# A change to a kernel

A Trainium2 kernel in raw Bass for eight cores. Each change is traced through the code before it is run; then its result is given, and at the end why.

## The inputs

From the reference program:

~~~python
kernel_name = 'mk_recurrent_d1_jaxref_1024_73f9ab'
def setup_inputs(seed: int = 0):
    np.random.seed(seed)
    _w = jnp.asarray
    def _L0_attn_setup():
        import jax, jax.numpy as jnp
        import numpy as np
        BS, L, D, N = (4, 2048, 1024, 16)
        key = jax.random.key(seed)
        ks = jax.random.split(key, 8)
        s = 1.0 / np.sqrt(D)
        x = jax.random.normal(ks[0], (BS, L, D), dtype=jnp.float32)
        W1 = jax.random.uniform(ks[1], (D, D), jnp.float32, -s, s)
        b1 = jax.random.uniform(ks[2], (D,), jnp.float32, -s, s)
        W2 = jax.random.uniform(ks[3], (D, N), jnp.float32, -s, s)
        b2 = jax.random.uniform(ks[4], (N,), jnp.float32, -s, s)
        W3 = jax.random.uniform(ks[5], (D, N), jnp.float32, -s, s)
        b3 = jax.random.uniform(ks[6], (N,), jnp.float32, -s, s)
        A = jax.random.normal(ks[7], (D, N), jnp.float32) * np.sqrt(2.0 / (D + N))
        return {'x': x, 'W1': W1, 'b1': b1, 'W2': W2, 'b2': b2, 'W3': W3, 'b3': b3, 'A': A}
    _L0_attn_in = _L0_attn_setup()
    def _L0_ffn_setup():
        import jax, jax.numpy as jnp
        import numpy as np
        IN_FEATURES = 1024
        ACT_BITS = 4
        def _hadamard(size: int) -> np.ndarray:
            h = np.array([[1.0]], dtype=np.float64)
            while h.shape[0] < size:
                h = np.block([[h, h], [h, -h]])
            return (h / np.sqrt(size)).astype(np.float32)
        def _quantize_activations(x, bits=ACT_BITS):
            pos = 2 ** (bits - 1) - 1
            neg = 2 ** (bits - 1)
            scale = jnp.clip(jnp.max(jnp.abs(jax.lax.stop_gradient(x)), axis=-1, keepdims=True), 1e-05) / pos
            q = jnp.clip(jnp.round(x / scale), -neg, pos) * scale
            return x + jax.lax.stop_gradient(q - x)
        def _ternary_quantize_ste(w):
            scale = jnp.clip(jnp.mean(jnp.abs(jax.lax.stop_gradient(w)), axis=1, keepdims=True), 1e-05)
            n = w / scale
            tern = jnp.where(n > 0.5, 1.0, jnp.where(n < -0.5, -1.0, 0.0))
            q = tern * scale
            return w + jax.lax.stop_gradient(q - w)
        key = jax.random.key(seed)
        k1, k2 = jax.random.split(key)
        x = jax.random.normal(k1, (8, 8192, IN_FEATURES), dtype=jnp.float32)
        bound = 1.0 / np.sqrt(IN_FEATURES)
        weight = jax.random.uniform(k2, (1024, IN_FEATURES), dtype=jnp.float32, minval=-bound, maxval=bound)
        return {'x': x, 'weight': weight}
    _L0_ffn_in = _L0_ffn_setup()
    _d = {
        "L0_attn_x": _L0_attn_in["x"],
        "L0_attn_W1": _L0_attn_in["W1"],
        "L0_attn_b1": _L0_attn_in["b1"],
        "L0_attn_W2": _L0_attn_in["W2"],
        "L0_attn_b2": _L0_attn_in["b2"],
        "L0_attn_W3": _L0_attn_in["W3"],
        "L0_attn_b3": _L0_attn_in["b3"],
        "L0_attn_A": _L0_attn_in["A"],
        "L0_ffn_weight": _L0_ffn_in["weight"],
    }
    _x0 = _d["L0_attn_x"]
    _d["L0_attn_x"] = jax.random.normal(jax.random.fold_in(jax.random.key(seed), 1), (2, 16384, 1024), dtype=_x0.dtype)
    del _x0
    return _d
~~~

## The kernel

This version passes the check below.

~~~python
import numpy as np
import ml_dtypes
from contextlib import ExitStack
import concourse.bass as bass
import concourse.mybir as mybir
from concourse.bass_utils import run_bass_kernel_spmd
F32 = mybir.dt.float32
BF16 = mybir.dt.bfloat16
F16 = mybir.dt.float16
AF = mybir.ActivationFunctionType
ALU = mybir.AluOpType
AX = mybir.AxisListType
NCORES = 8
DM = 1024
TPC = 32768 // NCORES
NT = TPC // 128
KC = 8
F = 2
LAG = 1
C0 = LAG
NX = 12
XL = NX - LAG - 2
NXN = F + 3
NXT = F + 3
NQT = F + LAG + 1
NQD = 4
NP = 4
NS = 8
LT = NT - 1
D_TAIL = NT - 2
TX = 4
TQ = 2
XS = (2, 3)
def _hadamard128_packed():
    h = np.array([[1.0]], dtype=np.float64)
    while h.shape[0] < 128:
        h = np.block([[h, h], [h, -h]])
    return np.ascontiguousarray(np.concatenate([h / 32.0, np.eye(128)], axis=1)).astype(np.float16)
def build_nc(nt=NT):
    nc = bass.Bass("TRN2", target_bir_lowering=False)
    x_hbm = nc.dram_tensor("x", [nt * 128, DM], F32, kind="ExternalInput").ap()
    w1_hbm = nc.dram_tensor("w1", [DM, DM], F32, kind="ExternalInput").ap()
    w23_hbm = nc.dram_tensor("w23", [128, KC * 32], F32, kind="ExternalInput").ap()
    b1_hbm = nc.dram_tensor("b1r", [1, DM], F32, kind="ExternalInput").ap()
    b23_hbm = nc.dram_tensor("b23r", [1, 32], F32, kind="ExternalInput").ap()
    wf_hbm = nc.dram_tensor("wf", [DM, DM], F32, kind="ExternalInput").ap()
    h_hbm = nc.dram_tensor("hpk", [128, 256], F16, kind="ExternalInput").ap()
    out_hbm = nc.dram_tensor("out", [nt * 128, DM], F32, kind="ExternalOutput").ap()
    with ExitStack() as es:
        S = lambda n, sh, dt: es.enter_context(nc.sbuf_tensor(n, sh, dt))
        SEM = lambda n: es.enter_context(nc.semaphore(n))
        W1c = [S(f"W1c{i}", [128, DM], BF16) for i in range(KC)]
        ternT = S("ternT", [128, KC * DM], BF16)
        Hs = S("Hs", [128, 256], F16)
        W23s = S("W23s", [128, KC * 32], BF16)
        b1f = S("b1f", [1, DM], F32)
        b23f = S("b23f", [1, 32], F32)
        ones = S("ones", [1, 128], BF16)
        w1r = S("w1r", [128, DM], BF16)
        c160 = S("c160", [128, 1], F32)
        ceps = S("ceps", [128, 1], F32)
        tgt = [S(f"tgt{i}", [128, DM], BF16) for i in range(2)]
        tlt = [S(f"tlt{i}", [128, DM], BF16) for i in range(2)]
        absum = S("absum", [128, KC], F32)
        sw = S("sw", [128, KC], F32)
        nsw = S("nsw", [128, KC], F32)
        swh = S("swh", [128, KC], F32)
        nswh = S("nswh", [128, KC], F32)
        wfx = [S(f"wfx{i}", [128, DM], F32) for i in range(2)]
        xb = [S(f"xb{i}", [128, DM], F32) for i in range(NX)]
        st6 = [S(f"st6_{i}", [128, 12], F32) for i in range(2)]
        mv = [S(f"mv{i}", [128, 2], F32) for i in range(4)]
        lnv = [S(f"lnv{i}", [128, 1], F32) for i in range(2)]
        rs = [S(f"rs{i}", [128, 1], F32) for i in range(4)]
        nm = [S(f"nm{i}", [128, 1], F32) for i in range(4)]
        xn = [S(f"xn{i}", [128, DM], F16) for i in range(NXN)]
        xnT = [S(f"xnT{i}", [128, DM], F16) for i in range(NXT)]
        uv = S("uv", [128, DM], F16)
        uw = S("uw", [128, DM], F16)
        wq = [S(f"wq{i}", [128, DM], F16) for i in range(2)]
        mx = S("mx", [128, 1], F32)
        nsa = [S(f"nsa{i}", [128, 1], F32) for i in range(NS)]
        ninv = [S(f"ninv{i}", [128, 1], F32) for i in range(2)]
        cw = S("cw", [128, 16], F32)
        bc = S("bc", [128, 16], F32)
        dot = [S(f"dot{i}", [128, 1], F32) for i in range(2)]
        ncc = [S(f"ncc{i}", [128, 1], F32) for i in range(NS)]
        xqm = [S(f"xqm{i}", [128, DM], BF16) for i in range(2)]
        xqb = [S(f"xqb{i}", [128, DM], BF16) for i in range(2)]
        xqT = [S(f"xqT{i}", [128, DM], BF16) for i in range(NQT)]
        ez = S("ez", [128, DM], F32)
        delta = [S(f"delta{i}", [128, DM], F16) for i in range(2)]
        qd = [S(f"qd{i}", [128, DM], F16) for i in range(NQD)]
        eo = S("eo", [128, DM], F32)
        lo = S("lo", [128, DM], F32)
        sg = [S(f"sg{i}", [128, DM], F16) for i in range(2)]
        p = [S(f"p{i}", [128, DM], F32) for i in range(NP)]
        wfst = [p[0], p[1], p[2], p[3], eo, lo, wfx[0], wfx[1]]
        psZ = es.enter_context(nc.psum_tensor("psZ", [128, DM], F32))
        psH = es.enter_context(nc.psum_tensor("psH", [128, DM], F32))
        psO = [es.enter_context(nc.psum_tensor(f"psO{i}", [128, DM], F32)) for i in range(2)]
        sHS = SEM("sHS"); sW23 = SEM("sW23"); sB1 = SEM("sB1"); sB23 = SEM("sB23")
        sW1 = [SEM(f"sW1_{i}") for i in range(KC)]
        sWF = [SEM(f"sWF_{i}") for i in range(KC)]
        sX = [SEM(f"sX_{i}") for i in range(NX)]
        sXS = {t: SEM(f"sXS_{t}") for t in XS}
        sXNT = [SEM(f"sXNT_{i}") for i in range(NXT)]
        sXQT = [SEM(f"sXQT_{i}") for i in range(NQT)]
        sST = [SEM(f"sST_{i}") for i in range(NP)]
        sSE = [SEM(f"sSE_{i}") for i in range(3)]
        pZ = SEM("pZ"); pO = SEM("pO"); pB = SEM("pB"); pH = SEM("pH"); pT = SEM("pT"); pX = SEM("pX"); pQ = SEM("pQ")
        pR23 = SEM("pR23"); pR1 = SEM("pR1")
        aXN = SEM("aXN"); aLV = SEM("aLV"); aRS = SEM("aRS"); aEZ = SEM("aEZ"); aLZ = SEM("aLZ"); aR1 = SEM("aR1")
        aRD = SEM("aRD"); aSH = SEM("aSH"); aEO = SEM("aEO"); aLO = SEM("aLO"); aSG = SEM("aSG"); aAB = SEM("aAB"); aTE = SEM("aTE"); aXT = SEM("aXT"); aQT = SEM("aQT")
        vK = SEM("vK"); vONE = SEM("vONE"); vSR1 = SEM("vSR1"); vSR23 = SEM("vSR23"); vCW = SEM("vCW"); vDOT = SEM("vDOT"); vU = SEM("vU"); vV = SEM("vV"); vW = SEM("vW"); vP = SEM("vP")
        vQ = SEM("vQ"); vQS = SEM("vQS"); vMX = SEM("vMX"); vNS = SEM("vNS"); vNI = SEM("vNI"); vNC = SEM("vNC")
        vST = SEM("vST"); vMV = SEM("vMV"); vNM = SEM("vNM"); vD = SEM("vD")
        vSW = SEM("vSW"); vTG = SEM("vTG")
        gD = SEM("gD"); gON = SEM("gON"); gXN = SEM("gXN"); gB1 = SEM("gB1"); gB23 = SEM("gB23")
        W23s3 = W23s[:].rearrange("p (c n) -> p c n", c=KC)
        ternT3 = ternT[:].rearrange("p (c n) -> p c n", c=KC)
        T3 = lambda b: b[:].rearrange("p (c n) -> p c n", c=KC)
        def wait_x(eng, t):
            if t in XS:
                eng.wait_ge(sXS[t], 16)
            else:
                eng.wait_ge(sX[t % NX], 16 * len([u for u in range(t % NX, t + 1, NX) if u not in XS]))
        def wait_xnt(eng, t):
            if t < TX:
                eng.wait_ge(aXT, t + 1)
            else:
                eng.wait_ge(sXNT[t % NXT], 16 * len([u for u in range(TX, t + 1) if u % NXT == t % NXT]))
        def wait_xqt(eng, t):
            if t < TQ:
                eng.wait_ge(aQT, t + 1)
            else:
                eng.wait_ge(sXQT[t % NQT], 16 * len([u for u in range(TQ, t + 1) if u % NQT == t % NQT]))
        block = es.enter_context(nc.Block())
        @block.sync
        def _(sp):
            def load(t):
                if t >= NX:
                    if t - NX < D_TAIL:
                        sp.wait_ge(gD, t - NX + 1)
                sp.dma_start(out=xb[t % NX][:], in_=x_hbm[t * 128:(t + 1) * 128, :]).then_inc(sX[t % NX], 16)
            load(0)
            load(1)
            sp.dma_start(out=Hs[:], in_=h_hbm[:]).then_inc(sHS, 16)
            sp.dma_start(out=b23f[:], in_=b23_hbm[:]).then_inc(sB23, 16)
            sp.dma_start(out=b1f[:], in_=b1_hbm[:]).then_inc(sB1, 16)
            for t in range(4, C0 + XL):
                sp.wait_ge(sWF[min(KC - 1, t + 1)], 16)
                load(t)
            def turn_xn(t):
                sp.wait_ge(gXN, t - TX + 1)
                if t >= NXT:
                    sp.wait_ge(pZ, t - NXT + 1)
                sp.dma_start(out=T3(xnT[t % NXT]), in_=T3(xn[t % NXN]), transpose=True).then_inc(sXNT[t % NXT], 16)
            turn_xn(TX)
            for c in range(C0, nt):
                t = c + F - 1
                if TQ <= t < nt:
                    sp.wait_ge(aSH, t + 1)
                    if t >= NQT:
                        sp.wait_ge(pO, 2 * (t - NQT) + 2)
                    sp.dma_start(out=T3(xqT[t % NQT]), in_=T3(xqb[t % 2]),
                                 transpose=True).then_inc(sXQT[t % NQT], 16)
                if c + XL < nt:
                    load(c + XL)
                if c + F + 2 < nt:
                    turn_xn(c + F + 2)
            sp.wait_ge(vD, 1)
            sp.dma_start(out=out_hbm[D_TAIL * 128:(D_TAIL + 1) * 128, :], in_=p[D_TAIL % NP][:]).then_inc(sSE[0], 16)
            for h in range(2):
                sp.wait_ge(vD, LT - D_TAIL + h + 1)
                sp.dma_start(out=out_hbm[LT * 128:(LT + 1) * 128, h * 512:(h + 1) * 512],
                             in_=p[LT % NP][:, h * 512:(h + 1) * 512]).then_inc(sSE[1 + h], 16)
            for s in sSE:
                sp.wait_ge(s, 16)
        @block.tensor
        def _(pe):
            def z1_first():
                wait_xnt(pe, 0)
                pe.wait_ge(vDOT, 1)
                for ic in range(KC):
                    if ic == 0:
                        pe.wait_ge(gB1, 1)
                    else:
                        pe.wait_ge(vSR1, ic + 1)
                    for h in range(2):
                        last = pe.matmul(psZ[:, h * 512:(h + 1) * 512], xnT[0][:, ic * 128:(ic + 1) * 128],
                                         W1c[ic][:, h * 512:(h + 1) * 512], start=(ic == 0), stop=(ic == KC - 1))
                last.then_inc(pZ, 1)
            def z1(t, h):
                if h == 0:
                    wait_xnt(pe, t)
                else:
                    pe.wait_ge(vDOT, t + 1)
                for ic in range(KC):
                    last = pe.matmul(psZ[:, h * 512:(h + 1) * 512], xnT[t % NXT][:, ic * 128:(ic + 1) * 128],
                                     W1c[ic][:, h * 512:(h + 1) * 512], start=(ic == 0), stop=(ic == KC - 1))
                if h == 1:
                    last.then_inc(pZ, 1)
            def o3(t, h):
                o = psO[t % 2]
                if h == 0:
                    if t == 0:
                        pe.wait_ge(aTE, KC)
                        pe.wait_ge(aXT, TX)
                    wait_xqt(pe, t)
                    if t >= 2:
                        pe.wait_ge(vP, t - 1)
                for ic in range(KC):
                    last = pe.matmul(o[:, h * 512:(h + 1) * 512], xqT[t % NQT][:, ic * 128:(ic + 1) * 128],
                                     ternT[:, ic * DM + h * 512:ic * DM + (h + 1) * 512],
                                     start=(ic == 0), stop=(ic == KC - 1))
                last.then_inc(pO, 1)
            def bcm(t):
                wait_xnt(pe, t)
                pe.wait_ge(gON, t + 1)
                if t == 0:
                    pe.wait_ge(gB23, 1)
                else:
                    pe.wait_ge(aEZ, t)
                for ic in range(KC):
                    last = pe.matmul(psZ[:, 512:544], xnT[t % NXT][:, ic * 128:(ic + 1) * 128],
                                     W23s[:, ic * 32:(ic + 1) * 32], start=(ic == 0), stop=(ic == KC - 1))
                last.then_inc(pB, 1)
            def xh(t):
                pe.wait_ge(vW, t + 1)
                if t >= 1:
                    pe.wait_ge(aRD, t)
                for a in range(KC):
                    sl = slice(a * 128, (a + 1) * 128)
                    last = pe.matmul(psH[:, sl], wq[t % 2][:, sl], Hs[:, 0:128], start=True, stop=True)
                last.then_inc(pH, 1)
            def turn(oc, b):
                pe.wait_ge(vTG, 2 * oc + 2)
                for ic in range(KC):
                    sl = slice(ic * 128, (ic + 1) * 128)
                    pe.matmul(psO[b][:, sl], tgt[oc % 2][:, sl], Hs[:, 128:256], start=True, stop=False)
                    last = pe.matmul(psO[b][:, sl], tlt[oc % 2][:, sl], Hs[:, 128:256], start=False, stop=True)
                last.then_inc(pT, 1)
            def turn_x(t, b):
                pe.wait_ge(aXN, t + 1)
                for ic in range(KC):
                    sl = slice(ic * 128, (ic + 1) * 128)
                    last = pe.matmul(psO[b][:, sl], xn[t % NXN][:, sl], Hs[:, 128:256], start=True, stop=True)
                last.then_inc(pX, 1)
            def turn_q(t, b):
                pe.wait_ge(aSH, t + 1)
                for ic in range(KC):
                    sl = slice(ic * 128, (ic + 1) * 128)
                    last = pe.matmul(psO[b][:, sl], xqb[t % 2][:, sl], Hs[:, 128:256], start=True, stop=True)
                last.then_inc(pQ, 1)
            def spread_w23():
                pe.wait_ge(sW23, 16)
                pe.wait_ge(aR1, 1)
                pe.matmul(psZ[:, 0:32], ones[:], W23s[0:1, 0:32], start=True, stop=True).then_inc(pR23, 1)
            def spread_w1():
                pe.wait_ge(vONE, 1)
                pe.wait_ge(sW1[0], 16)
                for h in range(2):
                    last = pe.matmul(psZ[:, h * 512:(h + 1) * 512], ones[:], W1c[0][0:1, h * 512:(h + 1) * 512],
                                     start=True, stop=True)
                last.then_inc(pR1, 1)
            pe.wait_ge(sHS, 16)
            turn_x(0, 0)
            spread_w1()
            spread_w23()
            xh(0)
            bcm(0)
            turn_x(1, 1)
            pe.wait_ge(aXT, 1)
            turn_x(2, 0)
            pe.wait_ge(aXT, 2)
            turn(0, 1)
            pe.wait_ge(aXT, 3)
            turn(1, 0)
            pe.wait_ge(aTE, 1)
            turn_q(0, 1)
            pe.wait_ge(aTE, 2)
            turn(2, 0)
            pe.wait_ge(aQT, 1)
            turn(3, 1)
            xh(1)
            z1_first()
            pe.wait_ge(aTE, 3)
            turn_x(3, 0)
            pe.wait_ge(aTE, 4)
            turn_q(1, 1)
            xh(2)
            pe.wait_ge(aXT, 4)
            turn(4, 0)
            bcm(1)
            pe.wait_ge(aQT, 2)
            turn(5, 1)
            pe.wait_ge(aTE, 5)
            turn(6, 0)
            pe.wait_ge(aTE, 6)
            turn(7, 1)
            z1(1, 0)
            z1(1, 1)
            for c in range(C0, nt + LAG):
                if C0 < c < LT - 1:
                    z1(c, 0)
                    z1(c, 1)
                o3(c - LAG, 0)
                if c + 1 < LT:
                    bcm(c + 1)
                elif c == LT:
                    bcm(LT)
                o3(c - LAG, 1)
                if c + F < nt:
                    xh(c + F)
                if LT - 1 <= c < nt:
                    z1(c, 0)
                    z1(c, 1)
        @block.scalar
        def _(ac):
            ac.preload_act_table_set("natural_log_exp_and_others")
            def rstd(t):
                if t == 0:
                    ac.wait_ge(vK, 2)
                ac.wait_ge(vMV, t + 1)
                ac.activation(lnv[t % 2][:], mv[t % 4][:, 1:2], AF.Ln, bias=ceps[:]).then_inc(aLV, 1)
                ac.wait_ge(aLV, t + 1)
                ac.activation(rs[t % 4][:], lnv[t % 2][:], AF.Exp, scale=-0.5).then_inc(aRS, 1)
            def normal(t):
                ac.wait_ge(vNM, t + 1)
                ac.activation(xn[t % NXN][:], xb[t % NX][:], AF.Identity,
                              bias=nm[t % 4][:], scale=rs[t % 4][:]).then_inc(aXN, 1)
            def evac_x(t, b):
                ac.wait_ge(pX, t + 1)
                ac.activation(xnT[t % NXT][:], psO[b][:], AF.Copy).then_inc(aXT, 1)
            def evac_q(t, b):
                ac.wait_ge(pQ, t + 1)
                ac.activation(xqT[t % NQT][:], psO[b][:], AF.Copy).then_inc(aQT, 1)
            def evac_w1r():
                ac.wait_ge(pR1, 1)
                ac.activation(w1r[:], psZ[:], AF.Copy).then_inc(aR1, 1)
            def round_q(t):
                ac.wait_ge(vNI, t + 1)
                if t >= 2:
                    ac.wait_ge(aSH, t - 1)
                ac.activation(xqm[t % 2][:], psH[:], AF.Identity, scale=ninv[t % 2][:],
                              bias=c160[:]).then_inc(aRD, 1)
            def shift(t):
                ac.wait_ge(aRD, t + 1)
                if TQ <= t - 2:
                    wait_xqt(ac, t - 2)
                elif t >= 2:
                    ac.wait_ge(pQ, t - 1)
                ac.activation(xqb[t % 2][:], xqm[t % 2][:], AF.Copy, scale=-1.0, bias=160.0).then_inc(aSH, 1)
            def exp_z(t):
                ac.wait_ge(pZ, t + 1)
                ac.activation(ez[:], psZ[:], AF.Exp).then_inc(aEZ, 1)
            def softplus(t):
                ac.wait_ge(aEZ, t + 1)
                if t >= 2:
                    ac.wait_ge(vQ, t - 1)
                ac.activation(delta[t % 2][:], ez[:], AF.Ln, bias=1.0).then_inc(aLZ, 1)
            def gate(t):
                ac.wait_ge(pO, 2 * t + 2)
                ac.activation(eo[:], psO[t % 2][:], AF.Exp, scale=nsa[t % NS][:]).then_inc(aEO, 1)
                ac.wait_ge(aEO, t + 1)
                ac.activation(lo[:], eo[:], AF.Ln, bias=1.0).then_inc(aLO, 1)
                ac.wait_ge(aLO, t + 1)
                if t >= 2:
                    ac.wait_ge(vQS, t - 1)
                ac.activation(sg[t % 2][:], lo[:], AF.Exp, scale=-1.0).then_inc(aSG, 1)
            def gate_half(t, h):
                sl = slice(h * 512, (h + 1) * 512)
                ac.wait_ge(pO, 2 * t + h + 1)
                ac.activation(eo[:, sl], psO[t % 2][:, sl], AF.Exp, scale=nsa[t % NS][:]).then_inc(aEO, 1)
                ac.wait_ge(aEO, t + h + 1)
                ac.activation(lo[:, sl], eo[:, sl], AF.Ln, bias=1.0).then_inc(aLO, 1)
                ac.wait_ge(aLO, t + h + 1)
                if h == 0:
                    ac.wait_ge(vQS, t - 1)
                ac.activation(sg[t % 2][:, sl], lo[:, sl], AF.Exp, scale=-1.0).then_inc(aSG, 1)
            def rowabs(oc):
                ac.wait_ge(sWF[oc], 16)
                if oc >= 2:
                    ac.wait_ge(aAB, oc - 1)
                ac.activation(sg[oc % 2][:], wfst[oc][:], AF.Abs, accum_out=absum[:, oc:oc + 1]).then_inc(aAB, 1)
            def evac_t(oc, b):
                ac.wait_ge(pT, oc + 1)
                ac.activation(ternT3[:, :, oc * 128:(oc + 1) * 128], T3(psO[b]),
                              AF.Copy).then_inc(aTE, 1)
            rstd(0)
            normal(0)
            rstd(1)
            evac_x(0, 0)
            evac_w1r()
            rowabs(0)
            rstd(2)
            normal(1)
            rowabs(1)
            normal(2)
            evac_x(1, 1)
            rowabs(2)
            evac_x(2, 0)
            round_q(0)
            rowabs(3)
            evac_t(0, 1)
            shift(0)
            rowabs(4)
            evac_t(1, 0)
            evac_q(0, 1)
            evac_t(2, 0)
            rstd(3)
            evac_t(3, 1)
            normal(3)
            rowabs(5)
            round_q(1)
            rowabs(6)
            shift(1)
            rowabs(7)
            exp_z(0)
            evac_x(3, 0)
            evac_q(1, 1)
            softplus(0)
            evac_t(4, 0)
            evac_t(5, 1)
            evac_t(6, 0)
            rstd(4)
            evac_t(7, 1)
            rstd(5)
            for c in range(C0, nt + LAG):
                if c + F - 1 < nt:
                    round_q(c + F - 1)
                if LT - 1 <= c < nt:
                    gate(c - LAG)
                if c < nt:
                    exp_z(c)
                if c + F - 1 < nt:
                    shift(c + F - 1)
                if c < nt:
                    softplus(c)
                if c + F + 3 < nt:
                    rstd(c + F + 3)
                if c - LAG == LT:
                    gate_half(LT, 0)
                    gate_half(LT, 1)
                elif c < LT - 1:
                    gate(c - LAG)
        @block.vector
        def _(dv):
            dv.memset(c160[:], 160.0).then_inc(vK, 1)
            dv.memset(ceps[:], 1e-5).then_inc(vK, 1)
            dv.memset(ones[:], 1.0).then_inc(vONE, 1)
            def stats(t):
                wait_x(dv, t)
                for half in range(2):
                    dv.bn_stats(st6[t % 2][:, 6 * half:6 * half + 6],
                                xb[t % NX][:, 512 * half:512 * half + 512]).then_inc(vST, 1)
            def aggr(t):
                dv.wait_ge(vST, 2 * t + 2)
                dv.bn_aggr(mv[t % 4][:], st6[t % 2][:]).then_inc(vMV, 1)
            def negmean(t):
                dv.wait_ge(aRS, t + 1)
                dv.tensor_scalar(nm[t % 4][:], mv[t % 4][:, 0:1], rs[t % 4][:], -1.0,
                                 ALU.mult, ALU.mult).then_inc(vNM, 1)
            def sums4(t):
                xT = xnT[t % NXT]
                wait_xnt(dv, t)
                dv.tensor_tensor(uv[:, 0:512], xT[:, 0:512], xT[:, 512:DM], ALU.add)
                dv.tensor_tensor(uv[:, 512:DM], xT[:, 0:512], xT[:, 512:DM], ALU.subtract).then_inc(vU, 1)
            def sums2(t):
                u3 = uv[:].rearrange("p (a b n) -> p a b n", a=2, b=2)
                w3 = uw[:].rearrange("p (a b n) -> p a b n", a=2, b=2)
                dv.wait_ge(vU, t + 1)
                dv.tensor_tensor(w3[:, :, 0, :], u3[:, :, 0, :], u3[:, :, 1, :], ALU.add)
                dv.tensor_tensor(w3[:, :, 1, :], u3[:, :, 0, :], u3[:, :, 1, :], ALU.subtract).then_inc(vV, 1)
            def sums1(t):
                u3 = uw[:].rearrange("p (a b n) -> p a b n", a=4, b=2)
                w3 = wq[t % 2][:].rearrange("p (a b n) -> p a b n", a=4, b=2)
                dv.wait_ge(vV, t + 1)
                if t >= 2:
                    dv.wait_ge(pH, t - 1)
                dv.tensor_tensor(w3[:, :, 0, :], u3[:, :, 0, :], u3[:, :, 1, :], ALU.add)
                dv.tensor_tensor(w3[:, :, 1, :], u3[:, :, 0, :], u3[:, :, 1, :], ALU.subtract).then_inc(vW, 1)
            def butterfly(t):
                sums4(t)
                sums2(t)
                sums1(t)
            def absmax(t):
                dv.wait_ge(pH, t + 1)
                dv.tensor_reduce(mx[:], psH[:], AX.X, ALU.max, apply_absolute_value=True).then_inc(vMX, 1)
                dv.wait_ge(vMX, t + 1)
                dv.tensor_scalar(nsa[t % NS][:], mx[:], 1e-5, -1.0 / 7.0, ALU.max, ALU.mult).then_inc(vNS, 1)
                dv.wait_ge(vNS, t + 1)
                dv.reciprocal(ninv[t % 2][:], nsa[t % NS][:]).then_inc(vNI, 1)
            def bcdot(t):
                dv.wait_ge(pB, t + 1)
                dv.tensor_copy(cw[:], psZ[:, 528:544]).then_inc(vCW, 1)
                dv.wait_ge(vCW, t + 1)
                dv.scalar_tensor_tensor(bc[:], psZ[:, 512:528], 1.0, cw[:], ALU.mult, ALU.mult,
                                        accum_out=dot[t % 2][:]).then_inc(vDOT, 1)
            def negscale(t):
                dv.wait_ge(vDOT, t + 1)
                dv.tensor_scalar(ncc[t % NS][:], dot[t % 2][:], nsa[t % NS][:], None,
                                 ALU.mult).then_inc(vNC, 1)
            def times_delta(t):
                dv.wait_ge(aLZ, t + 1)
                dv.tensor_tensor(qd[t % NQD][:], xn[t % NXN][:], delta[t % 2][:], ALU.mult).then_inc(vQ, 1)
            def times_gate(t):
                dv.wait_ge(aSG, t + 1)
                dv.wait_ge(vQ, t + 1)
                dv.tensor_tensor(qd[t % NQD][:], qd[t % NQD][:], sg[t % 2][:], ALU.mult).then_inc(vQS, 1)
            def product(t):
                dv.wait_ge(vQS, t + 1)
                dv.wait_ge(vNC, t + 1)
                if t >= NP:
                    dv.wait_ge(sST[t % NP], 16 * (t // NP))
                dv.scalar_tensor_tensor(p[t % NP][:], psO[t % 2][:], ncc[t % NS][:], qd[t % NQD][:],
                                        ALU.mult, ALU.mult).then_inc(vP, 1)
                if t >= D_TAIL:
                    dv.wait_ge(vP, t + 1)
                    dv.tensor_tensor(p[t % NP][:], xb[t % NX][:], p[t % NP][:], ALU.subtract).then_inc(vD, 1)
            def end_half(t, h):
                sl = slice(h * 512, (h + 1) * 512)
                dv.wait_ge(aSG, t + h + 1)
                dv.wait_ge(vQ, t + 1)
                dv.tensor_tensor(qd[t % NQD][:, sl], qd[t % NQD][:, sl], sg[t % 2][:, sl], ALU.mult).then_inc(vQS, 1)
                dv.wait_ge(vQS, t + h + 1)
                if h == 0:
                    dv.wait_ge(sST[t % NP], 16 * (t // NP))
                dv.scalar_tensor_tensor(p[t % NP][:, sl], psO[t % 2][:, sl], ncc[t % NS][:], qd[t % NQD][:, sl],
                                        ALU.mult, ALU.mult).then_inc(vP, 1)
                dv.wait_ge(vP, t + h + 1)
                dv.tensor_tensor(p[t % NP][:, sl], xb[t % NX][:, sl], p[t % NP][:, sl], ALU.subtract).then_inc(vD, 1)
            def less_row0(ic):
                if ic == 0:
                    dv.wait_ge(aR1, 1)
                dv.wait_ge(sW1[ic], 16)
                dv.tensor_tensor(W1c[ic][:], W1c[ic][:], w1r[:], ALU.subtract).then_inc(vSR1, 1)
            def less_row0_23():
                dv.wait_ge(pR23, 1)
                dv.tensor_tensor(W23s3, W23s3, psZ[:, 0:32].unsqueeze(1).broadcast_to([128, KC, 32]),
                                 ALU.subtract).then_inc(vSR23, 1)
            def scales(a, b):
                dv.wait_ge(aAB, b)
                dv.tensor_scalar(swh[:, a:b], absum[:, a:b], 0.5 / DM, 0.5e-5, ALU.mult, ALU.max)
                dv.tensor_scalar(sw[:, a:b], absum[:, a:b], 1.0 / DM, 1e-5, ALU.mult, ALU.max)
                dv.tensor_scalar(nswh[:, a:b], absum[:, a:b], -0.5 / DM, -0.5e-5, ALU.mult, ALU.min)
                dv.tensor_scalar(nsw[:, a:b], absum[:, a:b], -1.0 / DM, -1e-5, ALU.mult, ALU.min).then_inc(vSW, 1)
                dv.wait_ge(vSW, b // 2)
            def prep(oc):
                w = wfst[oc]
                if oc >= 2:
                    dv.wait_ge(pT, oc - 1)
                dv.tensor_scalar(tgt[oc % 2][:], w[:], swh[:, oc:oc + 1], sw[:, oc:oc + 1],
                                 ALU.is_gt, ALU.mult).then_inc(vTG, 1)
                dv.tensor_scalar(tlt[oc % 2][:], w[:], nswh[:, oc:oc + 1], nsw[:, oc:oc + 1],
                                 ALU.is_lt, ALU.mult).then_inc(vTG, 1)
            stats(0)
            aggr(0)
            negmean(0)
            stats(1)
            aggr(1)
            stats(2)
            negmean(1)
            aggr(2)
            butterfly(0)
            less_row0_23()
            negmean(2)
            less_row0(0)
            absmax(0)
            scales(0, 2)
            less_row0(1)
            prep(0)
            less_row0(2)
            prep(1)
            stats(3)
            scales(2, 4)
            less_row0(3)
            prep(2)
            less_row0(4)
            prep(3)
            less_row0(5)
            aggr(3)
            bcdot(0)
            butterfly(1)
            less_row0(6)
            negmean(3)
            less_row0(7)
            absmax(1)
            butterfly(2)
            scales(4, 6)
            negscale(0)
            prep(4)
            scales(6, 8)
            prep(5)
            stats(4)
            prep(6)
            bcdot(1)
            prep(7)
            aggr(4)
            stats(5)
            aggr(5)
            stats(6)
            aggr(6)
            for c in range(C0, nt + LAG + 1):
                if C0 < c < LT:
                    bcdot(c)
                if c + F - 1 < nt:
                    absmax(c + F - 1)
                if c + F < nt:
                    sums4(c + F)
                if 0 <= c - 1 < LT - 1:
                    times_delta(c - 1)
                if c + F < nt:
                    sums2(c + F)
                if 0 <= c - 1 - LAG < LT:
                    times_gate(c - 1 - LAG)
                if c + F < nt:
                    sums1(c + F)
                if 0 <= c - 1 - LAG < LT:
                    product(c - 1 - LAG)
                if c == LT:
                    bcdot(c)
                if LT - 1 <= c - 1 < nt:
                    times_delta(c - 1)
                if c - 1 - LAG == LT:
                    end_half(LT, 0)
                    end_half(LT, 1)
                if c + F + 4 < nt:
                    stats(c + F + 4)
                if c < nt:
                    negscale(c)
                if c + F + 4 < nt:
                    aggr(c + F + 4)
        @block.gpsimd
        def _(g):
            def load_w1(ic):
                g.dma_start(out=W1c[ic][:], in_=w1_hbm[ic * 128:(ic + 1) * 128, :]).then_inc(sW1[ic], 16)
            def load_wf(oc):
                g.dma_start(out=wfst[oc][:], in_=wf_hbm[oc * 128:(oc + 1) * 128, :]).then_inc(sWF[oc], 16)
            def load_xs(t):
                g.dma_start(out=xb[t][:], in_=x_hbm[t * 128:(t + 1) * 128, :]).then_inc(sXS[t], 16)
            load_xs(2)
            load_w1(0)
            load_wf(0)
            g.dma_start(out=W23s[:], in_=w23_hbm[:]).then_inc(sW23, 16)
            load_xs(3)
            load_wf(1)
            load_w1(1)
            load_wf(2)
            load_w1(2)
            load_wf(3)
            load_w1(3)
            load_wf(4)
            load_w1(4)
            load_w1(5)
            load_w1(6)
            load_w1(7)
            load_wf(5)
            load_wf(6)
            load_wf(7)
            g.wait_ge(vSR23, 1)
            g.wait_ge(sB23, 16)
            g.tensor_copy(W23s[0:1, 0:32], b23f[:]).then_inc(gB23, 1)
            g.wait_ge(vSR1, 1)
            g.wait_ge(sB1, 16)
            g.tensor_copy(W1c[0][0:1, :], b1f[:]).then_inc(gB1, 1)
            def feature0_one(t):
                g.wait_ge(vU, t + 1)
                g.memset(xnT[t % NXT][0:1, 0:128], 1.0).then_inc(gON, 1)
            def normal(t):
                g.wait_ge(aRS, t + 1)
                if t >= NXN:
                    g.wait_ge(vQ, t - NXN + 1)
                g.tensor_scalar(xn[t % NXN][:], xb[t % NX][:], mv[t % 4][:, 0:1], rs[t % 4][:],
                                ALU.subtract, ALU.mult).then_inc(gXN, 1)
            feature0_one(0)
            feature0_one(1)
            normal(4)
            feature0_one(2)
            for c in range(C0, nt):
                if c + F < nt:
                    feature0_one(c + F)
                t = c - 1 - LAG
                if t >= 0:
                    g.wait_ge(vP, t + 1)
                    g.tensor_tensor(p[t % NP][:], xb[t % NX][:], p[t % NP][:], ALU.subtract).then_inc(gD, 1)
                if c + F + 2 < nt:
                    normal(c + F + 2)
                if t >= 0:
                    g.wait_ge(gD, t + 1)
                    g.dma_start(out=out_hbm[t * 128:(t + 1) * 128, :], in_=p[t % NP][:]).then_inc(sST[t % NP], 16)
            for s in range(NP):
                g.wait_ge(sST[s], 16 * len(range(s, D_TAIL, NP)))
    return nc
_CACHE = {}
def kernel(L0_attn_x, L0_attn_W1, L0_attn_b1, L0_attn_W2, L0_attn_b2,
           L0_attn_W3, L0_attn_b3, L0_attn_A, L0_ffn_weight):
    del L0_attn_A
    x = np.ascontiguousarray(np.asarray(L0_attn_x, dtype=np.float32).reshape(32768, DM))
    W1 = np.ascontiguousarray(np.asarray(L0_attn_W1, dtype=np.float32))
    W23 = np.concatenate([np.asarray(L0_attn_W2, dtype=np.float32), np.asarray(L0_attn_W3, dtype=np.float32)], axis=1)
    W23 = np.ascontiguousarray(W23.reshape(KC, 128, 32).transpose(1, 0, 2).reshape(128, KC * 32))
    b1r = np.ascontiguousarray(np.asarray(L0_attn_b1, dtype=np.float32).reshape(1, DM))
    b23r = np.ascontiguousarray(np.concatenate(
        [np.asarray(L0_attn_b2, dtype=np.float32), np.asarray(L0_attn_b3, dtype=np.float32)]).reshape(1, 32))
    wf = np.ascontiguousarray(np.asarray(L0_ffn_weight, dtype=np.float32))
    if "nc" not in _CACHE:
        _CACHE["nc"] = build_nc()
        _CACHE["hpk"] = _hadamard128_packed()
    nc = _CACHE["nc"]
    common = dict(w1=W1, w23=W23, b1r=b1r, b23r=b23r, wf=wf, hpk=_CACHE["hpk"])
    in_maps = [dict(common, x=np.ascontiguousarray(x[i * TPC:(i + 1) * TPC])) for i in range(NCORES)]
    res = run_bass_kernel_spmd(nc, in_maps, core_ids=list(range(NCORES)))
    out = np.concatenate([np.asarray(r["out"]) for r in res.results], axis=0)
    return out.reshape(2, 16384, DM)
~~~

## The check

Each version is built for the chip and then run in the instruction-level simulator with its race detector on. The run must end, and the outputs must be finite and agree with the reference within bounds. A version can fail by a data race, a semaphore race, a deadlock, NaN or inf, wrong values, a read of memory that it has not written, or a refusal by the build. The simulator fills memory that was never written with NaN and refuses most reads of bytes that still belong to an earlier tile.

## Change 1, to the kernel above

~~~diff
--- before.py
+++ after.py
@@ -113,10 +113,10 @@
         aXN = SEM("aXN"); aLV = SEM("aLV"); aRS = SEM("aRS"); aEZ = SEM("aEZ"); aLZ = SEM("aLZ"); aR1 = SEM("aR1")
         aRD = SEM("aRD"); aSH = SEM("aSH"); aEO = SEM("aEO"); aLO = SEM("aLO"); aSG = SEM("aSG"); aAB = SEM("aAB"); aTE = SEM("aTE"); aXT = SEM("aXT"); aQT = SEM("aQT")
         vK = SEM("vK"); vONE = SEM("vONE"); vSR1 = SEM("vSR1"); vSR23 = SEM("vSR23"); vCW = SEM("vCW"); vDOT = SEM("vDOT"); vU = SEM("vU"); vV = SEM("vV"); vW = SEM("vW"); vP = SEM("vP")
-        vQ = SEM("vQ"); vQS = SEM("vQS"); vMX = SEM("vMX"); vNS = SEM("vNS"); vNI = SEM("vNI"); vNC = SEM("vNC")
+        vQ = SEM("vQ"); vQS = SEM("vQS"); vMX = SEM("vMX"); vNS = SEM("vNS"); vNI = SEM("vNI")
         vST = SEM("vST"); vMV = SEM("vMV"); vNM = SEM("vNM"); vD = SEM("vD")
         vSW = SEM("vSW"); vTG = SEM("vTG")
-        gD = SEM("gD"); gON = SEM("gON"); gXN = SEM("gXN"); gB1 = SEM("gB1"); gB23 = SEM("gB23")
+        gD = SEM("gD"); gON = SEM("gON"); gNC = SEM("gNC"); gXN = SEM("gXN"); gB1 = SEM("gB1"); gB23 = SEM("gB23")
         W23s3 = W23s[:].rearrange("p (c n) -> p c n", c=KC)
         ternT3 = ternT[:].rearrange("p (c n) -> p c n", c=KC)
         T3 = lambda b: b[:].rearrange("p (c n) -> p c n", c=KC)
@@ -462,11 +462,13 @@
                 dv.wait_ge(aRS, t + 1)
                 dv.tensor_scalar(nm[t % 4][:], mv[t % 4][:, 0:1], rs[t % 4][:], -1.0,
                                  ALU.mult, ALU.mult).then_inc(vNM, 1)
-            def sums4(t):
+            def sums4(t, h):
                 xT = xnT[t % NXT]
-                wait_xnt(dv, t)
-                dv.tensor_tensor(uv[:, 0:512], xT[:, 0:512], xT[:, 512:DM], ALU.add)
-                dv.tensor_tensor(uv[:, 512:DM], xT[:, 0:512], xT[:, 512:DM], ALU.subtract).then_inc(vU, 1)
+                if h == 0:
+                    wait_xnt(dv, t)
+                    dv.tensor_tensor(uv[:, 0:512], xT[:, 0:512], xT[:, 512:DM], ALU.add)
+                else:
+                    dv.tensor_tensor(uv[:, 512:DM], xT[:, 0:512], xT[:, 512:DM], ALU.subtract).then_inc(vU, 1)
             def sums2(t):
                 u3 = uv[:].rearrange("p (a b n) -> p a b n", a=2, b=2)
                 w3 = uw[:].rearrange("p (a b n) -> p a b n", a=2, b=2)
@@ -482,26 +484,35 @@
                 dv.tensor_tensor(w3[:, :, 0, :], u3[:, :, 0, :], u3[:, :, 1, :], ALU.add)
                 dv.tensor_tensor(w3[:, :, 1, :], u3[:, :, 0, :], u3[:, :, 1, :], ALU.subtract).then_inc(vW, 1)
             def butterfly(t):
-                sums4(t)
+                sums4(t, 0)
+                sums4(t, 1)
                 sums2(t)
                 sums1(t)
-            def absmax(t):
+            def row_max(t):
                 dv.wait_ge(pH, t + 1)
                 dv.tensor_reduce(mx[:], psH[:], AX.X, ALU.max, apply_absolute_value=True).then_inc(vMX, 1)
+            def neg_scale(t):
                 dv.wait_ge(vMX, t + 1)
                 dv.tensor_scalar(nsa[t % NS][:], mx[:], 1e-5, -1.0 / 7.0, ALU.max, ALU.mult).then_inc(vNS, 1)
+            def neg_inverse(t):
                 dv.wait_ge(vNS, t + 1)
                 dv.reciprocal(ninv[t % 2][:], nsa[t % NS][:]).then_inc(vNI, 1)
-            def bcdot(t):
+            def absmax(t):
+                row_max(t)
+                neg_scale(t)
+                neg_inverse(t)
+            def copy_c(t):
                 dv.wait_ge(pB, t + 1)
                 dv.tensor_copy(cw[:], psZ[:, 528:544]).then_inc(vCW, 1)
+            def dot_bc(t):
                 dv.wait_ge(vCW, t + 1)
+                if t >= 2:
+                    dv.wait_ge(gNC, t - 1)
                 dv.scalar_tensor_tensor(bc[:], psZ[:, 512:528], 1.0, cw[:], ALU.mult, ALU.mult,
                                         accum_out=dot[t % 2][:]).then_inc(vDOT, 1)
-            def negscale(t):
-                dv.wait_ge(vDOT, t + 1)
-                dv.tensor_scalar(ncc[t % NS][:], dot[t % 2][:], nsa[t % NS][:], None,
-                                 ALU.mult).then_inc(vNC, 1)
+            def bcdot(t):
+                copy_c(t)
+                dot_bc(t)
             def times_delta(t):
                 dv.wait_ge(aLZ, t + 1)
                 dv.tensor_tensor(qd[t % NQD][:], xn[t % NXN][:], delta[t % 2][:], ALU.mult).then_inc(vQ, 1)
@@ -511,7 +522,7 @@
                 dv.tensor_tensor(qd[t % NQD][:], qd[t % NQD][:], sg[t % 2][:], ALU.mult).then_inc(vQS, 1)
             def product(t):
                 dv.wait_ge(vQS, t + 1)
-                dv.wait_ge(vNC, t + 1)
+                dv.wait_ge(gNC, t + 1)
                 if t >= NP:
                     dv.wait_ge(sST[t % NP], 16 * (t // NP))
                 dv.scalar_tensor_tensor(p[t % NP][:], psO[t % 2][:], ncc[t % NS][:], qd[t % NQD][:],
@@ -589,7 +600,6 @@
             absmax(1)
             butterfly(2)
             scales(4, 6)
-            negscale(0)
             prep(4)
             scales(6, 8)
             prep(5)
@@ -603,12 +613,16 @@
             stats(6)
             aggr(6)
             for c in range(C0, nt + LAG + 1):
-                if C0 < c < LT:
-                    bcdot(c)
                 if c + F - 1 < nt:
-                    absmax(c + F - 1)
+                    row_max(c + F - 1)
                 if c + F < nt:
-                    sums4(c + F)
+                    sums4(c + F, 0)
+                if c + F - 1 < nt:
+                    neg_scale(c + F - 1)
+                if c + F < nt:
+                    sums4(c + F, 1)
+                if c + F - 1 < nt:
+                    neg_inverse(c + F - 1)
                 if 0 <= c - 1 < LT - 1:
                     times_delta(c - 1)
                 if c + F < nt:
@@ -628,10 +642,12 @@
                     end_half(LT, 1)
                 if c + F + 4 < nt:
                     stats(c + F + 4)
-                if c < nt:
-                    negscale(c)
+                if c + 1 < LT:
+                    copy_c(c + 1)
                 if c + F + 4 < nt:
                     aggr(c + F + 4)
+                if c + 1 < LT:
+                    dot_bc(c + 1)
         @block.gpsimd
         def _(g):
             def load_w1(ic):
@@ -674,11 +690,19 @@
                     g.wait_ge(vQ, t - NXN + 1)
                 g.tensor_scalar(xn[t % NXN][:], xb[t % NX][:], mv[t % 4][:, 0:1], rs[t % 4][:],
                                 ALU.subtract, ALU.mult).then_inc(gXN, 1)
+            def dot_scale(t):
+                g.wait_ge(vDOT, t + 1)
+                g.wait_ge(vNS, t + 1)
+                g.tensor_tensor(ncc[t % NS][:], dot[t % 2][:], nsa[t % NS][:], ALU.mult).then_inc(gNC, 1)
             feature0_one(0)
+            dot_scale(0)
             feature0_one(1)
             normal(4)
             feature0_one(2)
+            dot_scale(1)
             for c in range(C0, nt):
+                if C0 < c:
+                    dot_scale(c)
                 if c + F < nt:
                     feature0_one(c + F)
                 t = c - 1 - LAG
~~~

### Trace

1. Diff, in order.
 - Semaphores: `vNC` is dropped and `gNC` added.
 - `sums4(t, h)` is split in two halves of `uv`; `butterfly` calls both.
 - `absmax` is split into `row_max`, `neg_scale`, `neg_inverse` (`mx`, `nsa`, `ninv`; vMX, vNS, vNI).
 - `bcdot` is split into `copy_c` and `dot_bc`; the latter gains `dv.wait_ge(gNC, t - 1)` for t >= 2. `negscale` is removed.
 - `product` waits on gNC in place of vNC.
 - The prologue call `negscale(0)` goes.
 - The vector loop interleaves the pieces, moves bcdot(c) from the head of trip c to the tail of trip c-1, and loses `negscale(c)`.
 - GpSimd gains `dot_scale(t)`: reads `dot[t % 2]` and `nsa[t % NS]`, writes `ncc[t % NS]`, increments gNC.

2. Are names consistent? The only uses of vNC were in `negscale` and `product`, both replaced. `dot_scale` is a 128x1 F32 `tensor_tensor` with all operands in SBUF; the Trainium skill's PSUM page bars GpSimd from PSUM only, and none is touched. Legal.

3. Does the `sums4` split break the butterfly? Half 0 waits `wait_xnt`; half 1 increments vU after the read of the second half. `neg_scale` between them touches only `mx` and `nsa`. `sums2` waits vU >= t+1, as before, and `feature0_one`, which overwrites partition 0 of `xnT`, waits on the same vU. The first-half add has no increment, just as it had none when it sat directly before the subtract. A distance grows and nothing else changes, so this closes.

4. Does each bcdot run once? NT = 32, LT = 31. Old: `C0 < c < LT` gave 2..30 at the head of trip c. New: `c + 1 < LT` for c = 1..29 gives 2..30 at the tail of trips 1..29. bcdot(0) and bcdot(1) stay in the prologue, bcdot(31) stays under `c == LT`. Complete set, in order, so vCW and vDOT counts hold.

5. Can the earlier bcdot hang the vector queue? Trip c: `copy_c(c+1)` waits pB >= c+2, from bcm(c+1) on PE trip c. For c = 2 that follows z1(2) and o3(1,0), and needs aEZ >= 3 from exp_z(2), plus gON >= 4 from feature0_one(3), GpSimd trip 1. exp_z(2) follows round_q(3), which needs vNI from `neg_inverse(3)`, earlier in the same vector trip 2. z1(2,1) needs vDOT >= 3, from the tail of trip 1. o3(1,0) needs aSH >= 2 through aQT only. For c = 10, o3(9,0) needs vP >= 8, product(7), vector trip 9. `aggr(c+6)` is delayed behind `copy_c`, yet ACT trip c needs rstd(c+4), thus aggr(c+4) of trip c-2. No cycle.

6. GpSimd order: `dot_scale(c)` at the head of trip c waits vDOT >= c+1, tail of vector trip c-1, and vNS >= c+1, also trip c-1. Then feature0_one(c+2) waits vU >= c+3, head of vector trip c. `product(c-2)` in trip c needs gNC >= c-1, from trip c-2. Prologue: dot_scale(0) follows feature0_one(0), which bcm(0) needs; bcdot(0) on the vector queue precedes butterfly(1), so feature0_one(1) follows in time. dot_scale(1) follows feature0_one(2) and waits vDOT >= 2; bcm(1) needs gON >= 2 and aEZ >= 1, neither after dot_scale(1). Last: dot_scale(31) in trip 31 waits vDOT >= 32, from bcdot(31) in vector trip 31 after product(29), which needs gNC >= 30 only. No hang.

7. Are reused slots safe? `dot[t % 2]`: dot_bc(t) waits gNC >= t-1, which is dot_scale(t-2) done; for t = 31 that is gNC >= 30. `nsa[t % 8]`: neg_scale(t+8) in trip t+7 comes after product(t) waited gNC >= t+1 in trip t+2. `ncc[t % 8]`: dot_scale(t+8) comes after GpSimd's own `g.wait_ge(vP, t + 1)` in trip t+2. These three close by those lines.

8. psZ bank 1: `copy_c` and `dot_bc` read columns 512..543 after pB, and z1(t,1) waits vDOT >= t+1 before writing there. exp_z(t) waits pZ, after that. No bank collision from the move.

9. Every reader of `ncc`, now that the writer is on another engine: `product(t)` carries `dv.wait_ge(gNC, t + 1)`. It is called for t = `c - 1 - LAG` in 0..30 (`< LT`), so the largest gNC value the vector queue waits for there is 31, i.e. dot_scale(30). The other reader is `end_half(31, h)`: `scalar_tensor_tensor(p[t % NP][:, sl], psO[t % 2][:, sl], ncc[t % NS][:], ...)`, reading `ncc[7]`. Its waits are aSG >= 32, 33; vQ >= 32; vQS; `sST[3] >= 112`; and vP. No gNC.

10. Does another chain order dot_scale(31) before that read? It writes `ncc[7]` on GpSimd trip 31 and makes gNC 32. What GpSimd issues afterwards: the subtract for tile 29 (gD 30) and the store of tile 29 on sST[1]. gD is waited on by SP loads, up to tile 31 - 12 = 19, so gD >= 20, and by GpSimd itself. The vector queue's last sST waits are sST[1] >= 112 (product(29), store 25), sST[2] >= 112 (product(30), store 26) and sST[3] >= 112 (store 27, issued in trip 29). aSG comes from ACT, which waits pO, vQS and aLO; vQ comes from the vector queue itself. dot_bc(31) waits gNC >= 30, and precedes dot_scale(31) in any case. No path carries gNC = 32 to the vector engine.

11. Before the change, `negscale(31)` ran on the vector queue in trip 31, two trips before end_half, so no semaphore was needed in end_half beyond the queue and the semaphore waits between. With the writer on GpSimd, the engines are independent and synchronise only through semaphores, as the Trainium skill's architecture page says. In time dot_scale(31) would normally be long finished, so the value is likely right, but the write and the read stay unordered on every schedule.

12. Weighing: deadlock, slot reuse and bank use close. The one open place is the last tile's `ncc[7]`, written by `dot_scale(31)` and read by both `end_half` calls without a gNC >= 32 wait. A race detector that follows semaphores should report it as an unordered SBUF write and read; the forecast is a data race.

Verdict before the run: it fails with a data race (chance of passing: 5 in 100).

### Result

The version failed with a data race.

~~~text
RaceCondition: Single-core race (core 0)
READ(ncc7) without proper synchronization with prior op WRITE(ncc7) which is Pool instruction #175, but this READ is only synchronized with Pool instructions through #172.
Prior Instruction I-4679 :  PL TensorTensor out=[dt.float32@ncc7_set:[[1, 128], [1, 1]]] in=[dt.float32@dot1_set:[[1, 128], [1, 1]], dt.float32@nsa7_set:[[1, 128], [1, 1]]] op=AluOpType.mult  update:S[gNC]++1
Current Instruction I-4284 : DVE TensorScalarPtr out=[dt.float32@p3_set:[[1024, 128], [1, 512]]] in=[dt.float32@psO1_set:[[1024, 128], [1, 512]], dt.float32@ncc7_set:[[1, 128], [1, 1]], dt.float16@qd3_set:[[1024, 128], [1, 512]]] op0=AluOpType.mult reverse0=False op1=AluOpType.mult reverse1=False apply_transpose=False is_tensor_scalar_addr=False is_scalar_tensor_tensor=True is_tensor_tensor_scan=False negate_second_output=False  update:S[vP]++1
~~~

## Trying a fix

Steps 9 and 10 found this fault: the message's write of `ncc7` is `dot_scale(31)`, Pool instruction #175, and the read, I-4284 into `p3` from `psO1` and `qd3`, is in `end_half(31, h)`, ordered with Pool only through #172. A wait for gNC >= 32 before the first half's read is missing.

~~~diff
--- before.py
+++ after.py
@@ -538,4 +538,5 @@
                 dv.wait_ge(vQS, t + h + 1)
                 if h == 0:
+                    dv.wait_ge(gNC, t + 1)
                     dv.wait_ge(sST[t % NP], 16 * (t // NP))
                 dv.scalar_tensor_tensor(p[t % NP][:, sl], psO[t % 2][:, sl], ncc[t % NS][:], qd[t % NQD][:, sl],
~~~

`end_half(31, 0)` now waits gNC >= 32, which only the completed `dot_scale(31)` reaches, and the second half follows on the same queue. That writer needs vDOT >= 32 and vNS >= 32, both made before `end_half`, and the GpSimd subtracts before it need only earlier products, so no deadlock arises. gNC ends at exactly 32. The remaining risk is a second fault hidden by this late stop, such as in the split and moved vector work. Chance of passing: 92 in 100.

The patched version passed the check.

The pass confirms the cure: `end_half(31, 0)` waits for gNC at 32 before it reads `ncc7`, and the second half is covered by coming later on the same queue. It also shows no further fault behind the first in the split and moved vector work, in the simulator only, as the patched version was not run on a chip. The wait sits just before the read, adds no order beyond the one needed, and keeps the whole change.

## Why change 1 failed

The deciding rule is on the Trainium skill's architecture page: engines run in parallel and synchronize only through semaphores. Before the change the vector queue's own order, with the semaphore waits between, protected the read. On a chip nothing orders the pair either, so a late GpSimd write would leave tile 23's factor in slot 7 and give wrong values. That is unlikely in time, since the read comes two vector trips later; not run.

The trace in hindsight. The forecast was right and by the real cause. Steps 9 and 10 decided it, and their counts hold on a recount: gNC 31 after product(30), sST[3] at 112 and gD 20.

Step 5 is false in "ACT trip c needs rstd(c+4), thus aggr(c+4) of trip c-2": the scalar loop calls `rstd(c + F + 3)`, which with F = 2 is rstd(c+5), and that needs aggr(c+5) of vector trip c-1. Still no cycle follows, since the `copy_c(c)` ahead of that aggr needs bcm(c), whose aEZ >= c comes from exp_z(c-1) in ACT trip c-1.

The patched version passing settles the doubts on deadlock, on the reuse of `dot`, `nsa` and `ncc`, and on the moved psZ reads, for the simulator only.

To carry over. When a value's writer moves to another engine and its semaphore is renamed, list every reader of the buffer, including the special path for the last tile, and check that each is ordered after the write, by its own wait for the new count or by another chain of waits; a reader once covered by the writer's own queue, with the semaphore waits between, may have no wait for the new count.
